# A change to a kernel

A Trainium2 kernel in raw Bass for eight cores. Each change is traced through the code before it is run; then its result is given, and at the end why.

## The inputs

From the reference program:

~~~python
kernel_name = 'mk_recurrent_d2_jaxref_1024_f71ae9'
~~~

The reference program's inputs, by name, type and shape, before any split over the cores:

~~~text
L0_attn_x: float32 [8, 2048, 1024]
L0_attn_Wz: float32 [1024, 1024]
L0_attn_bz: float32 [1024]
L0_attn_Wh: float32 [1024, 1024]
L0_attn_bh: float32 [1024]
L0_ffn_w_gate: int32 [3072, 1024]
L0_ffn_w_up: int32 [3072, 1024]
L0_ffn_w_down: int32 [1024, 3072]
L1_attn_W_qkv: float32 [3072, 1024]
L1_ffn_W_r: float32 [1024, 1024]
L1_ffn_W_k: float32 [1024, 1024]
L1_ffn_W_v: float32 [1024, 1024]
L1_ffn_mu_r: float32 [1024]
L1_ffn_mu_k: float32 [1024]
~~~

## The kernel

This version passes the check below. Parts that the changes do not touch are left out, as marked.

~~~python
import collections
import contextlib
import numpy as np
import ml_dtypes
import concourse.bass as bass
import concourse.mybir as mybir
from concourse.bass_utils import run_bass_kernel_spmd
F32 = mybir.dt.float32
BF16 = mybir.dt.bfloat16
F16 = mybir.dt.float16
I32 = mybir.dt.int32
AF = mybir.ActivationFunctionType
# ... lines 13 to 16 left out
NC8, NM, NT = 8, 24, 16
# ... lines 18 to 24 left out
XRK = X1 + 16384
TMP = XRK + 16384
WR = TMP + 8192
ZZ = WR + 8192
ST = ZZ + 10240
SQ = ST + 2048
SB = SQ + 2048
COLS = SB + 4608
KACT, WQ, WK = HB, HB + 8192, HB + 16384
PT, PB = (HB, HB + 8192, TMP), HB + 16384
XRH, XKH = (XRK, X1), (XRK + 8192, X1 + 8192)
WD = ZZ
HS = ZZ + 6144
GG = HS + 2048
MD, ACCX, ACCQ = SB, HS, ST
RS, TS, GO, AQK = GG, HS, ZZ, ZZ
VV, YY = X1, XRK
XC, GC = WR, WR + 4096
OUTC = [ZZ + 8192, ZZ + 9216, ST, ST + 1024]
TT, WX = XRK + 8192, XRK + 4096
SBUFS = [SB, SB + 1536, SB + 3072, TMP + 2048]
SBUFS1, P5S, P5S1 = SBUFS[:3] + [ZZ + 2048], [GG, GG + 1024], [ZZ + 4096, ZZ + 5120]
# ... lines 47 to 60 stand in the diff
        self.sem, self.table, self.known, self.step, self.n = sem, table, known, step, 0
    def did(self, *key):
        self.n += self.step
        self.table[key] = self.n
        return self.step
    def at(self, *key):
        return self.table[key] if self.known else self.table.get(key, 1)
# ... lines 68 to 71 left out
def emit(tables, known):
    nc = bass.Bass("TRN2", target_bir_lowering=False, dynamic_dma_scratch_size=8192)
    te, ve, se, po, sy = nc.tensor, nc.vector, nc.scalar, nc.gpsimd, nc.sync
    def din(name, shape, dt):
        return nc.dram_tensor(name, shape, dt, kind="ExternalInput").ap()
# ... lines 77 to 96 left out
    S = es.enter_context(nc.sbuf_tensor("S", [128, COLS], BF16))
    ones = es.enter_context(nc.sbuf_tensor("ones", [128, 128], BF16))
    ident = es.enter_context(nc.sbuf_tensor("ident", [128, 128], F16))
    CB = es.enter_context(nc.sbuf_tensor("CB", [128, 64], F32))
    BN = es.enter_context(nc.sbuf_tensor("BN", [128, 16 * 12], F32))
    MV = es.enter_context(nc.sbuf_tensor("MV", [128, 64], F32))
# ... lines 103 to 106 left out
    def hf16(col, n):
        return S[:, col:col + n].bitcast(F16)
    def fp(col, n):
        return S[:, col:col + 2 * n].bitcast(F32)
    def ps(b, n=512):
        return PS[:, b * 512:b * 512 + n]
# ... lines 113 to 116 left out
    def count(name, step=1):
# ... lines 118 to 120 left out
    tr, gate, up, down, zed, hid = [count("pe_" + n) for n in ("tr", "gate", "up", "down", "zed", "hid")]
    sums, kay, ar, vee, fold = [count("pe_" + n) for n in ("sums", "kay", "ar", "vee", "fold")]
    yproj, score, attn = [count("pe_" + n) for n in ("yproj", "score", "attn")]
    prod = count("pe_prod")
    eps_set, bn, aggr, vnorm, vcopy, htile = [count("v_" + n) for n in ("eps", "bn", "aggr", "norm", "copy", "htile")]
    nbz, zhalf, bterm, aterm, scan, carry = [count("v_" + n) for n in ("nbz", "zhalf", "bterm", "aterm", "scan", "carry")]
    sg, xone, allx, allq, hi, lo = [count("v_" + n) for n in ("sg", "xone", "allx", "allq", "hi", "lo")]
    mub, musq, var, cent, xnone = [count("v_" + n) for n in ("mub", "musq", "var", "cent", "xnone")]
    edf, emul, edge, mixr, mixk = [count("v_" + n) for n in ("edf", "emul", "edge", "mixr", "mixk")]
    gprod, ycopy, vvcopy, smax, nmax, omul, oadd = [
        count("v_" + n) for n in ("gprod", "ycopy", "vvcopy", "smax", "nmax", "omul", "oadd")]
    tee, wsum, mid, c22, kact1 = [count("v_" + n) for n in ("tee", "wsum", "mid", "c22", "kact")]
    amean, astat, anorm, acopy, sil = [count("a_" + n) for n in ("mean", "stat", "norm", "copy", "sil")]
    gsil, tanh, square, lnv, rstd1 = [count("a_" + n) for n in ("gsil", "tanh", "square", "lnv", "rstd1")]
    relu, kact, rtanh, gout, fcopy = [count("a_" + n) for n in ("relu", "kact", "rtanh", "gout", "fcopy")]
# ... lines 136 to 138 left out
    accx, accq, pcent, mdf = [count("p_" + n) for n in ("accx", "accq", "cent", "mdf")]
# ... lines 140 to 143 left out
    place = tables.setdefault("banks", {})
    before = {}
    wseq, ends, step = [], [], 0
    for h in range(2):
        for m in range(4):
            wseq += [("g", h, m), ("u", h, m)]
            ends += [step + PLAIN[h].index((m, 1))] * 2
        step += 8
        for i, (kind, _, p) in enumerate(UNITS[h]):
# ... lines 153 to 162 stand in the diff
    for o in range(NC8):
        wseq += [("v", 0, o), ("r", 0, o)]
        ends += [step + o, step + o]
    step += NC8
    wseq += [("k", 1, o) for o in range(4)]
    ends += [step + o for o in range(4)]
    step += 4
    for i, (kind, _, p) in enumerate(UNITS1):
        wseq += [(kind, 1, 2 * p), (kind, 1, 2 * p + 1)]
        ends += [step + i, step + i + 1]
    wpos = {key: k for k, key in enumerate(wseq)}
# ... lines 174 to 176 left out
    for k, (kind, _, _) in enumerate(wseq):
        q = min(range(12 if kind in "gu" else 8), key=lambda q: (holder[q], q))
        slots.append(q)
        held.append(holder[q])
        holder[q] = k
# ... lines 182 to 188 stand in the diff
        kind, h, i = wseq[k]
        if kind in "gu" and i < 4:
            return up.sem, up.at(h, i, 1)
        if (kind, h, i // 2) in ORDER:
            return prod.sem, prod.at(4 if i % 2 else 2, kind, h, i // 2)
        if kind in "zh":
            return hid.sem, hid.at(h, i, 1)
        return (kay.sem, kay.at(h, i)) if kind == "k" else (vee.sem, vee.at(h, i))
# ... lines 197 to 205 stand in the diff
        kind, h, p = u
        if kind == "V":
            return xn_sum(h, (3, 2, 1, 4)[n - 1], c)[:, p * 128:(p + 1) * 128]
        if n == 3 and kind != "y":
# ... lines 210 to 212 left out
        kind, h, p = u
# ... lines 214 to 218 left out
    def t_part(u, n, c):
        kind, h, _ = u
        if kind == "y":
            return xn_sum(0, n, c)
        if kind == "V":
            return bf(WVS + (n - 1) * 2048 + c * 512, 512)
# ... lines 225 to 231 stand in the diff
        kind, h, p = u
        if kind == "y":
            return [(2 * p + a, s) for a in range(2) for s in range(2)]
        if kind == "V":
            return [(8 * h + p + 4 * a, s) for a in range(2) for s in range(2)]
        return [(h, 2 * p + a, s) for a in range(2) for s in range(2)]
    def place_of(u, n):
        return place[(u, (0, 2, 3, 1)[n])]
# ... lines 240 to 254 stand in the diff
    def xb_tile(i):
        return hf16(XRK + (i % 4) * 1024, 1024)
    def normed(i):
        return (anorm.sem, anorm.at(i)) if i in ACT_NORMS else (vnorm.sem, vnorm.at(i))
    def xb_read(i):
        return (tr.sem, tr.at(i)) if i < 8 else (l_xn[i % 4].sem, l_xn[i % 4].at(i))
# ... lines 261 to 263 left out
        return (acopy.sem, acopy.at(i)) if i in ACT_COPIES else (vcopy.sem, vcopy.at(i))
    def xn_span(h, c, s):
        return hf16(XN + h * 8192 + c * 1024 + s * 512, 512)
    def xn_half(h):
        return chunks(hf16(XN + h * 8192, 8192), 8)
    def xn_tile(tt, c):
        return hf16(XN + (tt // 8) * 8192 + c * 1024 + (tt % 8) * 128, 128)
    def h_span(m, s):
# ... lines 272 to 277 stand in the diff
        return bf(HS + n * 512, 512)
    stats1 = [(fp(ST, 512), fp(ST + 1024, 512)), (fp(SQ, 512), fp(SQ + 1024, 512))]
    def on_pool(h, n):
        return h == 0 or n % 2 == 1
    def centring(h, n):
        s, q = n // 4, n % 4
        x = chunks(fp(X1 + q * 4096, 2048), 2)[:, :, s * 512:(s + 1) * 512]
        mu = stats1[s][0].rearrange("p (c j) -> p c j", c=1)
        return x, bass.broadcast_tensor_aps(x, mu)[1], chunks(fp(TMP + 4096 * (n % 2), 1024), 2)
# ... lines 287 to 294 left out
    def tensor():
        free = collections.deque((b, (l_id.sem, 16)) for b in range(8))
        def take(key, bank=None):
            b, old = next(x for x in free if bank in (None, x[0]))
# ... lines 299 to 312 left out
        def transpose(i):
            te.wait_ge(*normed(i))
            b, old = take(("tr", i))
# ... lines 316 to 324 left out
        def gate_up(h, m, s, other=None):
            k = wpos["g", h, m]
            te.wait_ge(*w_here(k))
            b, old = take(("g", h, m, s))
# ... lines 329 to 334 left out
            b, old = take(("u", h, m, s))
# ... lines 336 to 338 left out
        def unit_1(u):
            if u[0] == "y":
                te.wait_ge(fcopy.sem, fcopy.at(u[2] // 2, 7))
            elif u[0] == "V":
                te.wait_ge(l_wvt.sem, l_wvt.at(7))
            else:
                te.wait_ge(*w_here(wpos[u[0], u[1], 2 * u[2]]))
            _, old = take((u, 0))
            te.wait_ge(*old)
            if u == ("v", 1, 0):
                te.wait_ge(kact.sem, kact.at(1, 3))
            product((u, 0), True, [(a_tile(u, 0, c), b_span(u, c, 0)) for c in range(4)]).then_inc(prod.sem, prod.did(1, *u))
            take((u, 1))
            _, old = take((u, 2))
            te.wait_ge(*old)
            if u[0] == "V":
                te.wait_ge(tee.sem, tee.at("n", u[1], 3))
            else:
                te.wait_ge(wsum.sem, wsum.at(4, *u))
            te.wait_ge(*tee_here(u, 1))
            product((u, 2), True, [(s_slice(u, 1, c), t_part(u, 1, c)) for c in range(4)]).then_inc(
                prod.sem, prod.did(5, *u))
        def unit_2(u):
            te.wait_ge(seed1.sem, seed1.at(*u))
            if u == ("v", 1, 0):
                te.wait_ge(kact1.sem, kact1.at(1, 6, 1))
                te.wait_ge(kact.sem, kact.at(1, 7, 1))
            product((u, 0), False, [(a_tile(u, 0, 4 + c), b_span(u, 4 + c, 0)) for c in range(4)]).then_inc(
                prod.sem, prod.did(2, *u))
            give((u, 0), *block_read(u, 0))
            te.wait_ge(*tee_here(u, 2))
            product((u, 1), False, [(s_slice(u, 2, c), t_part(u, 2, c)) for c in range(4)]).then_inc(
                prod.sem, prod.did(6, *u))
        def unit_3(u):
            te.wait_ge(mid.sem, mid.at(*u))
            if u[0] != "V":
                te.wait_ge(wsum.sem, wsum.at(3, *u))
            te.wait_ge(*tee_here(u, 3))
            product((u, 1), False, [(s_slice(u, 3, c), t_part(u, 3, c)) for c in range(4)]).then_inc(
                prod.sem, prod.did(7, *u))
            take((u, 3))
            product((u, 2), False, [(s_slice(u, 4, c), b_span(u, 4 + c, 1)) for c in range(4)]).then_inc(prod.sem, prod.did(3, *u))
            give((u, 2), *block_read(u, 1))
        def unit_4(u):
            te.wait_ge(seed3.sem, seed3.at(*u))
            te.wait_ge(*tee_here(u, 4))
            product((u, 3), False, [(a_tile(u, 1, 4 + c), t_part(u, 4, c)) for c in range(4)]).then_inc(
                prod.sem, prod.did(4, *u))
            give((u, 1), *block_read(u, 3))
# ... lines 388 to 394 stand in the diff
            if m0 == 0:
                te.wait_ge(l_d[kd % 2].sem, l_d[kd % 2].at(kd))
                b, old = take(("d", h, e, s))
                te.wait_ge(*old)
            for m in range(m0, m1):
                if e == 0 and m == NM - 2:
                    te.wait_ge(htile.sem, htile.at(h, NM - 1, 1 - s))
                    te.wait_ge(htile.sem, htile.at(h, NM - 1, s))
                ins = te.matmul(ps(place["d", h, e, s]), bf(WD + (kd % 2) * 3072 + m * 128, 128), h_span(m, s),
                                start=(m == 0), stop=(m == NM - 1), skip_group_check=True)
            if m1 == NM:
                ins.then_inc(down.sem, down.did(h, e, s))
                give(("d", h, e, s), gsil.sem, gsil.at(h, e, s))
        def zed_hid(h, e):
            k = wpos["z", h, e]
            te.wait_ge(*w_here(k))
            te.wait_ge(*w_here(k + 1))
            for s in range(2):
                b, old = take(("z", h, e, s))
                give(("z", h, e, s), tanh.sem, tanh.at(h, e, s))
                te.wait_ge(*old)
                mms(b, [(w_tile(k, c), xn_span(h, c, s)) for c in range(NC8)]).then_inc(zed.sem, zed.did(h, e, s))
                b, old = take(("h", h, e, s))
                give(("h", h, e, s), bterm.sem, bterm.at(h, e, s))
                te.wait_ge(*old)
                mms(b, [(w_tile(k + 1, c), xn_span(h, c, s)) for c in range(NC8)]).then_inc(hid.sem, hid.did(h, e, s))
        def norm_sums(h, i):
            te.wait_ge(lo.sem, lo.at(h, i))
            for s in range(2):
                b, old = take(("sum", h, i, s))
# ... lines 425 to 428 left out
        def both_spans(key, k, col, done, *reader):
# ... lines 430 to 432 left out
            for s in range(2):
                b, old = take((*key, s), first + s)
# ... lines 435 to 439 left out
        def y_unit(e, q):
            te.wait_ge(fcopy.sem, fcopy.at(e // 4, 7))
            b, old = take(("Y", e, q))
# ... lines 443 to 464 left out
        def av_unit(q, dc, lo=0, hi=512):
# ... lines 466 to 469 left out
            b, old = take(("o", q, dc, lo))
# ... lines 471 to 483 left out
        for h in range(2):
# ... lines 485 to 493 left out
            us = UNITS[h]
            for i, u in enumerate(us):
                unit_1(u)
                if i:
                    unit_3(us[i - 1])
                unit_2(u)
                if i:
                    unit_4(us[i - 1])
            down_part(h, 0, 0, 0, 5)
            unit_3(us[-1])
            down_part(h, 0, 0, 5, 8)
# ... lines 505 to 512 stand in the diff
        te.wait_ge(mixk.sem, mixk.at(0, 7))
        for o in range(NC8):
            k = wpos["k", 0, o]
            te.wait_ge(*w_here(k))
            both_spans(("k", 0, o), k, XKH[0], kay, relu.sem, relu.at(0, o))
            if o in (2, 3):
                norm_sums(1, o - 2)
        for o in range(NC8):
# ... lines 521 to 523 left out
            both_spans(("r", 0, o), k + 1, XRH[0], ar, rtanh.sem, rtanh.at(0, o))
            te.wait_ge(kact.sem, kact.at(0, 7))
            both_spans(("v", 0, o), k, KACT, vee, gprod.sem, gprod.at(0, o))
        te.wait_ge(mixk.sem, mixk.at(1, 7))
        for o in range(4):
            k = wpos["k", 1, o]
            te.wait_ge(*w_here(k))
            both_spans(("k", 1, o), k, XKH[1], kay, relu.sem, relu.at(1, o))
# ... lines 532 to 541 left out
        for hf in range(2):
            for c in range(NC8):
                b, old = take(("f", hf, c))
# ... lines 545 to 575 left out
    def vector():
# ... lines 577 to 589 left out
        def copy(i):
            dst = xn_half(i // 8)[:, :, (i % 8) * 128:(i % 8 + 1) * 128]
# ... lines 592 to 597 left out
        def block_out(u, n):
            kind, h, _ = u
# ... lines 600 to 605 left out
            elif kind == "k" and n < 2:
                ve.wait_ge(relu.sem, relu.at(h, o, s))
                ve.tensor_mul(bf(KACT + o * 1024 + s * 512, 512), r_block(n), r_block(n)).then_inc(
                    kact1.sem, kact1.did(h, o, s))
            elif kind == "y" and n < 2:
                ve.wait_ge(*block_formed(u, n))
                ve.tensor_copy(bf(YY + blocks(u)[n][0] * 2048 + s * 512, 512), c).then_inc(
                    ycopy.sem, ycopy.did(*blocks(u)[n]))
            elif kind == "V" and n < 2:
                ve.wait_ge(*block_formed(u, n))
                ve.tensor_copy(bf(VV + blocks(u)[n][0] * 1024 + s * 512, 512), c).then_inc(
                    vvcopy.sem, vvcopy.did(*blocks(u)[n]))
            elif kind == "v":
                ve.wait_ge(rtanh.sem, rtanh.at(h, o, s))
                ve.wait_ge(*block_formed(u, n))
                ve.scalar_tensor_tensor(r_block(n), r_block(n), 1.0, c, ALU.add, ALU.mult).then_inc(
                    gprod.sem, gprod.did(h, o, s))
        def subtract(x, t, n, *key):
# ... lines 624 to 626 left out
            ve.tensor_sub(t[n - 1], a, b).then_inc(tee.sem, tee.did(*key))
        def x_tees(h, n):
            x = xn_half(h)
            t = [chunks(hf16(TT + i * 2048, 2048), 4) for i in range(4)]
            if n == 1:
# ... lines 632 to 638 stand in the diff
        def mix_tees(kind, n):
            x = chunks(bf({"k": XKH, "r": XRH}[kind][1], 8192), 8)
            t = [chunks(bf(TOF[kind] + i * 2048, 2048), 4) for i in range(4)]
            if n == 1:
                done = kay if kind == "k" else ar
                ve.wait_ge(done.sem, done.at(0, 7))
                ve.wait_ge(mixk.sem, mixk.at(1, 7))
            if n in (2, 4):
                ve.wait_ge(tee.sem, tee.at(kind, n // 2))
            subtract(x, t, n, kind, n)
        def kact_tees(n, c, m):
# ... lines 650 to 658 left out
            if n in (2, 4):
                ve.wait_ge(tee.sem, tee.at("v", 1, 0) if n == 2 else tee.at("v", 2, c // 2))
            a, b = {1: (lo[:, :, 512:1024], lo[:, :, 0:512]), 2: (hi[:, :, 512:1024], t[0]),
                    3: (hi[:, :, 512:1024], lo[:, :, 512:1024]), 4: (hi[:, :, 0:512], t[1])}[n]
            ve.tensor_sub(t[n - 1], a, b).then_inc(tee.sem, tee.did("v", n, c // 2))
# ... lines 664 to 672 left out
        def wv_tees(n):
# ... lines 674 to 679 left out
            if n in (2, 4):
                ve.wait_ge(tee.sem, tee.at("w", n // 2))
            a, b, op = {1: (lo[:, :, 0:512], lo[:, :, 512:1024], ALU.subtract), 2: (hi[:, :, 512:1024], t[0], ALU.subtract),
                        3: (hi[:, :, 512:1024], lo[:, :, 512:1024], ALU.add), 4: (hi[:, :, 0:512], t[1], ALU.subtract)}[n]
            ve.tensor_tensor(t[n - 1], a, b, op).then_inc(tee.sem, tee.did("w", n))
        def y_sums(u):
# ... lines 686 to 690 left out
            if p == 0:
                ve.wait_ge(prod.sem, prod.at(4, *UNITS1[-1]))
# ... lines 693 to 698 left out
        def s_sums(u):
            if u[0] == "V":
                return
            if u[0] == "y":
                y_sums(u)
                return
            kind, h, p = u
# ... lines 706 to 713 stand in the diff
            ve.tensor_sub(s_part(u, 2), s_part(u, 1), a[:, 0:512]).then_inc(wsum.sem, wsum.did(2, *u))
            ve.tensor_sub(b[:, 0:512], a[:, 0:512], b[:, 0:512]).then_inc(wsum.sem, wsum.did(3, *u))
            ve.wait_ge(wsum.sem, wsum.at(2, *u))
            ve.tensor_sub(s_part(u, 4), a[:, 512:1024], s_part(u, 2)).then_inc(wsum.sem, wsum.did(4, *u))
        def add_p5(u, last):
            if last:
                ve.wait_ge(seed3.sem, seed3.at(*u))
                ve.tensor_add(ps(place[(u, 1)]), p5_copy(u), ps(place[(u, 1)])).then_inc(c22.sem, c22.did(*u))
            else:
                ve.wait_ge(p5copy.sem, p5copy.at(*u))
                ve.wait_ge(prod.sem, prod.at(6, *u))
                ve.tensor_add(ps(place[(u, 2)]), p5_copy(u), ps(place[(u, 1)])).then_inc(mid.sem, mid.did(*u))
        def unit_period(us, i):
            if i:
                add_p5(us[i - 1], True)
                block_out(us[i - 1], 1)
                block_out(us[i - 1], 3)
            if i < len(us):
                block_out(us[i], 0)
                add_p5(us[i], False)
            if i:
                block_out(us[i - 1], 2)
            if i + 2 < len(us):
                s_sums(us[i + 2])
# ... lines 738 to 746 stand in the diff
            ve.tensor_add(fp(ACCQ, 1024), fp(ACCQ, 1024), fp(SQ, 1024)).then_inc(allq.sem, allq.did(h))
            ve.wait_ge(allq.sem, allq.at(h))
            high_low(h, 1, fp(ACCQ, 1024))
        def high_low(h, i, a):
# ... lines 751 to 768 stand in the diff
            init = 0.0 if h == 0 else CB[:, CAR + e:CAR + e + 1]
            ve.tensor_tensor_scan(zv, av, zv, init, ALU.mult, ALU.add).then_inc(scan.sem, scan.did(h, e))
            ve.wait_ge(scan.sem, scan.at(h, e))
            if h == 0:
                ve.tensor_copy(CB[:, CAR + e:CAR + e + 1], zv[:, 1023:1024]).then_inc(carry.sem, carry.did(e))
                ve.wait_ge(carry.sem, carry.at(e))
            ve.wait_ge(gsil.sem, gsil.at(h, e, 1))
            ve.tensor_mul(zv, zv, g).then_inc(sg.sem, sg.did(h, e))
            ve.wait_ge(sg.sem, sg.at(h, e))
            ve.wait_ge(l_xt[e].sem, l_xt[e].at(h, e))
            ve.tensor_add(x1_chunk(e), zv, x1_chunk(e)).then_inc(xone.sem, xone.did(h, e))
        def norm_mean(h):
            ve.wait_ge(lo.sem, lo.at(h, 1))
            for s in range(2):
                mu, rs = stats1[s]
                ve.wait_ge(sums.sem, sums.at(h, 0, s))
                ve.tensor_scalar(mu, ps(place["sum", h, 0, s]), 1.0 / D, None, ALU.mult).then_inc(mub.sem, mub.did(h, s))
# ... lines 786 to 794 left out
        def affine(h, n):
# ... lines 796 to 801 left out
            done = pcent if on_pool(h, n) else cent
# ... lines 803 to 809 left out
        def first_column(h):
            xf = xn_half(h)[:, :, 0:1]
            dst = [chunks(bf(o, 8192), 8)[:, :, 0:1] for o in (XRH[h], XKH[h])]
# ... lines 813 to 868 left out
        for h in range(2):
            for n, (m, s) in enumerate(PLAIN[h]):
# ... lines 871 to 873 left out
                if h == 0:
# ... lines 875 to 888 left out
                    elif n == 7:
                        x_tees(0, 3)
                        ve.wait_ge(l_cb.sem, 16)
                        ve.tensor_scalar(CB[:, NBZ:NBZ + 8], CB[:, 0:8], 0.5, None, ALU.mult).then_inc(nbz.sem, nbz.did())
# ... lines 893 to 901 left out
                elif n == 5:
                    s_sums(UNITS[1][1])
            for i in range(len(UNITS[h]) + 1):
                unit_period(UNITS[h], i)
                if h == 0 and i < 16:
                    if i % 2 == 0:
                        stats(8 + i // 2)
                    else:
# ... lines 910 to 918 stand in the diff
                        ve.wait_ge(prod.sem, prod.at(4, *UNITS[1][-1]))
                        first_column(0)
                        mix(0, 0)
# ... lines 922 to 930 left out
        for o in range(NC8):
# ... lines 932 to 938 left out
            ve.wait_ge(rtanh.sem, rtanh.at(0, o))
# ... lines 940 to 979 left out
    def scalar():
        def norm(i):
# ... lines 982 to 986 left out
            se.activation(xb_tile(i), x_tile(i), AF.Identity, scale=MV[:, 32 + i:33 + i],
                          bias=MV[:, 48 + i:49 + i]).then_inc(anorm.sem, anorm.did(i))
# ... lines 989 to 995 left out
        def copy(i):
            dst = xn_half(i // 8)[:, :, (i % 8) * 128:(i % 8 + 1) * 128]
# ... lines 998 to 1007 left out
        def block_out(u, n):
            kind, h, _ = u
            o, s = blocks(u)[n][-2:]
            c = ps(place_of(u, n))
            if kind == "g":
                se.wait_ge(*block_formed(u, n))
                old = before_unit(u, 1)
                se.wait_ge(htile.sem, htile.at(*(blocks(old)[n] if old else (h, *PLAIN[h][4 + n]))))
                se.activation(sil_slot(n), c, AF.Silu, scale=1.0 / 127.0).then_inc(sil.sem, sil.did(h, o, s))
            elif kind == "k":
                old = before_unit(u, 1)
# ... lines 1019 to 1030 left out
            elif kind == "r":
                se.wait_ge(*block_formed(u, n))
                if before_unit(u, 2)[0] == "r":
                    se.wait_ge(gout.sem, gout.at(*blocks(before_unit(u, 2))[n]))
                else:
                    se.wait_ge(*((kact.sem, kact.at(1, 7, n - 2)) if n >= 2 else (kact1.sem, kact1.at(1, 6, n))))
                se.activation(r_block(n), c, AF.Tanh, scale=0.5).then_inc(rtanh.sem, rtanh.did(h, o, s))
        def copy_out(u, n):
            kind, h, _ = u
            if kind in "yV" and n >= 2:
                o, s = blocks(u)[n]
                dst, done = (YY + o * 2048, yact) if kind == "y" else (VV + o * 1024, vact)
                se.wait_ge(*block_formed(u, n))
                se.activation(bf(dst + s * 512, 512), ps(place_of(u, n)), AF.Identity).then_inc(done.sem, done.did(o, s))
        def gate_out(u, n):
# ... lines 1046 to 1048 left out
            _, o, s = blocks(u)[n]
            se.wait_ge(gprod.sem, gprod.at(h, o, s))
            old = (o - 2, 1) if p else (6 + o, 0)
            se.wait_ge(s_g[o % 2].sem, s_g[o % 2].at(*old))
            se.activation(bf(GO + (o % 2) * 1024 + s * 512, 512), r_block(n), AF.Silu, scale=0.5).then_inc(
                gout.sem, gout.did(h, o, s))
        def unit_copies(u):
            se.wait_ge(prod.sem, prod.at(1, *u))
            se.wait_ge(*before[(u, 1)])
            se.activation(ps(place[(u, 1)]), ps(place[(u, 0)]), AF.Identity).then_inc(seed1.sem, seed1.did(*u))
# ... lines 1059 to 1065 stand in the diff
            se.wait_ge(prod.sem, prod.at(7, *u))
            se.wait_ge(*before[(u, 3)])
            se.activation(ps(place[(u, 3)]), ps(place[(u, 1)]), AF.Identity).then_inc(seed3.sem, seed3.did(*u))
        def unit_period(us, i):
            if i < len(us):
                unit_copies(us[i])
            if i:
                unit_seed(us[i - 1])
            if i >= 2:
                gate_out(us[i - 2], 2)
            if i:
                block_out(us[i - 1], 1)
            if i < len(us):
                block_out(us[i], 0)
            if i:
                block_out(us[i - 1], 3)
                copy_out(us[i - 1], 3)
                block_out(us[i - 1], 2)
                copy_out(us[i - 1], 2)
                gate_out(us[i - 1], 1)
                gate_out(us[i - 1], 3)
# ... lines 1087 to 1096 stand in the diff
                se.wait_ge(down.sem, down.at(h, e, s))
                if e >= 2 or h:
# ... lines 1099 to 1104 stand in the diff
                se.wait_ge(zed.sem, zed.at(h, e, s))
                if e >= 2 or h:
                    se.wait_ge(xone.sem, xone.at(*((h, e - 2) if e >= 2 else (0, 6 + e))))
                se.activation(av[:, s * 512:(s + 1) * 512], ps(place[("z", h, e, s)]), AF.Tanh, scale=0.5,
                              bias=CB[:, NBZ + e:NBZ + e + 1]).then_inc(tanh.sem, tanh.did(h, e, s))
        def norm_roots(h):
            for s in range(2):
                rs = stats1[s][1]
                se.wait_ge(var.sem, var.at(h, s))
                se.activation(rs, rs, AF.Ln, bias=CB[:, EPS:EPS + 1]).then_inc(lnv.sem, lnv.did(h, s))
            for s in range(2):
                rs = stats1[s][1]
                se.wait_ge(lnv.sem, lnv.at(h, s))
                se.activation(rs, rs, AF.Exp, scale=-0.5).then_inc(rstd1.sem, rstd1.did(h, s))
        def softmax(j):
# ... lines 1120 to 1125 left out
            if j == 0:
                se.wait_ge(prod.sem, prod.at(4, *UNITS2[-1]))
            se.activation(pb, sc, AF.Exp, scale=QSCALE, bias=mx(j, 2), accum_out=mx(j, 3)).then_inc(
# ... lines 1129 to 1134 left out
            se.activation(pb, sc, AF.Exp, scale=QSCALE, bias=nb).then_inc(exp2.sem, exp2.did(j))
# ... lines 1136 to 1143 left out
        for h in range(2):
            for n, (m, s) in enumerate(PLAIN[h]):
# ... lines 1146 to 1150 left out
                elif h == 0 and n == 0:
                    norm(5)
                elif h == 0 and n == 1:
                    copy(4)
                    copy(5)
                    norm(6)
                elif h == 0 and n == 2:
                    copy(6)
            for i in range(len(UNITS[h]) + 1):
# ... lines 1160 to 1167 stand in the diff
        def k_square(h, o):
            rt = fp(HS, 1024)
            b = place["k", h, o, 0]
            se.wait_ge(kay.sem, kay.at(h, o))
            if o:
                se.wait_ge(kact.sem, kact.at(h, o - 1))
            elif h:
                se.wait_ge(gout.sem, gout.at(0, 7))
                se.wait_ge(vee.sem, vee.at(0, 7))
            else:
                se.wait_ge(accq.sem, accq.at(1, 6))
            se.activation(rt, PS[:, b * 512:(b + 2) * 512], AF.Relu).then_inc(relu.sem, relu.did(h, o))
            se.wait_ge(relu.sem, relu.at(h, o))
# ... lines 1181 to 1187 left out
        for o in range(NC8):
            b = place["r", 0, o, 0]
            se.wait_ge(ar.sem, ar.at(0, o))
            if o:
                se.wait_ge(gprod.sem, gprod.at(0, o - 1))
# ... lines 1193 to 1217 left out
    def gpsimd():
        def root_of(i, n=1):
            v = MV[:, i * 2:(i + n) * 2].rearrange("p (t k) -> p t k", k=2)[:, :, 1:2]
            rs, half = [MV[:, o:o + n].rearrange("p (t k) -> p t k", k=1) for o in (32 + i, 56)]
            for q in range(i, i + n):
                if q == 2:
                    po.wait_ge(astat.sem, astat.at(q))
                else:
                    po.wait_ge(aggr.sem, aggr.at(q))
            po.tensor_scalar(rs, v, EPS_LN, None, ALU.add).then_inc(veps.sem, veps.did(i))
            po.wait_ge(veps.sem, veps.at(i))
            if i == 0:
                po.wait_ge(halves.sem, halves.at())
            root.did(i + n - 1)
            root.table[(i,)] = root.n
            po.tensor_tensor(rs, rs, half, ALU.pow).then_inc(root.sem, 1)
        def norm_bias(i):
            m, f = (MV[:, 60:61], 32.0) if i == 2 else (MV[:, i * 2:i * 2 + 1], -1.0)
            po.wait_ge(root.sem, root.at(i))
            po.tensor_scalar(MV[:, 48 + i:49 + i], m, MV[:, 32 + i:33 + i], f, ALU.mult, ALU.mult).then_inc(
                nbias0.sem, nbias0.did(i))
        def w_load(k):
# ... lines 1240 to 1246 stand in the diff
                w_load(k)
                k += 1
            return k
        def join_sums(h, e):
# ... lines 1251 to 1262 stand in the diff
            a, b, t = centring(h, n)
            po.wait_ge(mub.sem, mub.at(h, n // 4))
            po.wait_ge(sums.sem, sums.at(h, 1, 1))
            if n >= 2:
                po.wait_ge(xnone.sem, xnone.at(h, n - 2))
            po.tensor_tensor(t, a, b, ALU.subtract).then_inc(pcent.sem, pcent.did(h, n))
        def differ(h, c):
            if c > 7:
                return
            po.wait_ge(xnone.sem, xnone.at(h, 7))
            if c >= 2 or h:
                po.wait_ge(mixk.sem, mixk.at(*((h, c - 2) if c >= 2 else (0, 6 + c))))
            po.tensor_tensor(difference(c), xn_half(h)[:, c, 1:1024], xn_half(h)[:, c, 0:1023],
                             ALU.subtract).then_inc(mdf.sem, mdf.did(h, c))
        def d_load(k):
            if k >= 16:
                return
            if k >= 2:
                po.wait_ge(down.sem, down.at((k - 2) // 8, (k - 2) % 8, 1))
            po.dma_start(bf(WD + (k % 2) * 3072, 3072), wd[k % 8]).then_inc(l_d[k % 2].sem, l_d[k % 2].did(k))
        def late_load(i):
            if i < 16:
                dst, src = (WK, wkn) if i % 2 else (WQ, wqn)
                po.dma_start(bf(dst + (i // 2) * 1024, 1024), src[i // 2]).then_inc(
# ... lines 1287 to 1326 left out
        k, step = 8, 0
        for h in range(2):
            for n in range(8):
                if h == 0 and n == 7:
                    po.wait_ge(up.sem, up.at(0, 3, 1))
# ... lines 1332 to 1334 left out
                step += 1
            for i in range(len(UNITS[h]) + 1):
                if h == 1 and i < 16 and i % 2 == 0:
                    centre(0, i // 2)
                k = w_loads(k, step)
                if h == 0 and i < 16 and i % 2 == 0:
                    root_of(8 + i // 2)
                step += 1
# ... lines 1343 to 1353 stand in the diff
        po.wait_ge(hid.sem, hid.at(1, 7, 1))
        for o in range(NC8):
            if o >= 4:
                for n in (2 * (o - 4), 2 * (o - 4) + 1):
                    centre(1, n)
            k = w_loads(k, step)
            late_load(o)
            step += 1
# ... lines 1362 to 1373 left out
        po.wait_ge(prod.sem, prod.at(4, *UNITS1[-1]))
# ... lines 1375 to 1380 left out
    def sync():
# ... lines 1382 to 1397 left out
        for i in range(8, NT):
            dst = xn_half(1)[:, :, (i % 8) * 128:(i % 8 + 1) * 128]
# ... lines 1400 to 1419 left out
        def p_transpose(j):
# ... lines 1421 to 1426 left out
            dst = chunks(bf(PT[q % 3], 8192), 16)[:, :, i * 128:(i + 1) * 128]
# ... lines 1428 to 1499 left out
~~~

## The check

Each version is built for the chip and then run in the instruction-level simulator with its race detector on. The run must end, and the outputs must be finite and agree with the reference within bounds. A version can fail by a data race, a semaphore race, a deadlock, NaN or inf, wrong values, a read of memory that it has not written, or a refusal by the build. The simulator fills memory that was never written with NaN and refuses most reads of bytes that still belong to an earlier tile.

## Change 1, to the kernel above

~~~diff
--- before.py
+++ after.py
@@ -47,14 +47,16 @@
 SBUFS2, P5S2 = [ST + i * 2048 for i in range(4)], [GG, GG + 1024]
 TXN, WVS = (HB, HB + 8192), HB + 16384
 RB = [HS, HS + 1024, GG, GG + 1024]
-TOF = {"g": TT, "u": TT, "k": XRK + 8192, "r": XRK, "v": TMP}
+SBUFSZ, P5SZ, ACC0 = SBUFS[:3], [XRK, XRK + 1024], XRK + 2048
+TOF = {"g": TT, "u": TT, "z": TT, "h": TT, "k": XRK + 8192, "r": XRK, "v": TMP}
 HILO = [TMP + 4096 + i * 1024 for i in range(4)]
 NBZ, BH, MUR, MUK, EPS, CAR = 32, 8, 16, 24, 40, 48
 PLAIN = [[(m, s) for s in range(2) for m in range(4)], [(m, s) for m in range(4) for s in range(2)]]
 UNITS = [[(kind, h, p) for p in range(2, NM // 2) for kind in "gu"] for h in range(2)]
 UNITS1 = [("k", 1, p) for p in range(2, 4)] + [(kind, 1, p) for p in range(4) for kind in "rv"]
 UNITS2 = [("y", 0, p) for p in range(4)] + [("V", h, i) for h in range(2) for i in range(4)]
-ORDER = {u: i for us in (*UNITS, UNITS1, UNITS2) for i, u in enumerate(us)}
+UNITSZ = [(kind, 0, p) for p in range(3) for kind in "zh"]
+ORDER = {u: i for us in (*UNITS, UNITSZ, UNITS1, UNITS2) for i, u in enumerate(us)}
 ACT_NORMS, ACT_COPIES = (0, 1, 2, 4, 5, 6), (2, 4, 5, 6)
 class Count:
     def __init__(self, sem, table, known, step=1):
@@ -153,10 +155,15 @@
             wseq += [(kind, h, 2 * p), (kind, h, 2 * p + 1)]
             ends += [step + i, step + i + 1]
         step += len(UNITS[h]) + 1
-        for e in range(NC8):
+        if h == 0:
+            for p in range(3):
+                wseq += [(kind, 0, 2 * p + a) for kind in "zh" for a in range(2)]
+                ends += [step + p] * 4
+            step += 3
+        for e in range(6 - 6 * h, NC8):
             wseq += [("z", h, e), ("h", h, e)]
-            ends += [step + e, step + e]
-        step += NC8
+            ends += [step, step]
+            step += 1
     wseq += [("k", 0, o) for o in range(NC8)]
     ends += [step + o for o in range(NC8)]
     step += NC8
@@ -182,7 +189,7 @@
     def w_col(k):
         return WR + slots[k] * 1024 if slots[k] < 8 else WX + (slots[k] - 8) * 1024
     def w_tile(k, c):
-        return (hf16 if wseq[k][0] in "gu" else bf)(w_col(k) + c * 128, 128)
+        return (hf16 if wseq[k][0] in "guzh" else bf)(w_col(k) + c * 128, 128)
     def w_here(k):
         return l_w[slots[k]].sem, l_w[slots[k]].at(k)
     def w_used(k):
@@ -197,9 +204,9 @@
     def layer1(u):
         return u in UNITS1
     def s_part(u, n):
-        sets = SBUFS2 if u[0] == "y" else SBUFS1 if layer1(u) else SBUFS
-        col = sets[ORDER[u] % 4] + (0, 512, 1536, 1024)[n - 1]
-        return (hf16 if u[0] in "gu" else bf)(col, 512)
+        sets = SBUFS2 if u[0] == "y" else SBUFS1 if layer1(u) else SBUFSZ if u[0] in "zh" else SBUFS
+        col = sets[ORDER[u] % len(sets)] + (0, 512, 1536, 1024)[n - 1]
+        return (hf16 if u[0] in "guzh" else bf)(col, 512)
     def xn_sum(h, n, c):
         return hf16(TXN[h] + (n - 1) * 2048 + c * 512, 512)
     def s_slice(u, n, c):
@@ -225,7 +232,7 @@
         return (bf if layer1(u) else hf16)(TOF[kind] + (n - 1) * 2048 + c * 512, 512)
     def b_span(u, c, s):
         kind, h, _ = u
-        if kind in "guy":
+        if kind in "guyzh":
             return xn_span(h, c, s)
         return bf({"k": XKH[1], "r": XRH[1], "v": KACT, "V": TMP}[kind] + c * 1024 + s * 512, 512)
     def blocks(u):
@@ -240,15 +247,15 @@
     def block_formed(u, n):
         return (c22.sem, c22.at(*u)) if n == 3 else (prod.sem, prod.at(n + 2, *u))
     def block_read(u, n):
-        done = {"g": sil, "u": htile, "k": relu, "r": rtanh, "v": gprod,
+        done = {"g": sil, "u": htile, "k": relu, "z": tanh, "h": bterm, "r": rtanh, "v": gprod,
                 "y": yact if n >= 2 else ycopy, "V": vact if n >= 2 else vvcopy}[u[0]]
         return done.sem, done.at(*blocks(u)[n])
     def p5_copy(u):
-        return fp((P5S2 if u in UNITS2 else P5S1 if layer1(u) else P5S)[ORDER[u] % 2], 512)
+        return fp((P5S2 if u in UNITS2 else P5S1 if layer1(u) else P5SZ if u[0] in "zh" else P5S)[ORDER[u] % 2], 512)
     def r_block(n):
         return fp(RB[n], 512)
     def before_unit(u, n):
-        us = UNITS2 if u in UNITS2 else UNITS1 if layer1(u) else UNITS[u[1]]
+        us = UNITS2 if u in UNITS2 else UNITS1 if layer1(u) else UNITSZ if u[0] in "zh" else UNITS[u[1]]
         return us[ORDER[u] - n] if ORDER[u] >= n else None
     def x_tile(i):
         return fp(X1 + (i % 8) * 2048, 1024)
@@ -272,6 +279,8 @@
         return bf(HB + m * 1024 + s * 512, 512)
     def x1_chunk(e):
         return fp(X1 + e * 2048, 1024)
+    def square_col(h, e):
+        return ACCQ if e == 0 else HS if h == 0 and e % 2 == 0 else SQ
     def mx(j, i):
         return CB[:, 56 + (j % 2) * 4 + i:57 + (j % 2) * 4 + i]
     def sil_slot(n):
@@ -388,7 +397,8 @@
             give((u, 3), *block_read(u, 2))
         def tee_here(u, n):
             kind, h, _ = u
-            return tee.sem, tee.at(*{"g": ("x", h, n), "u": ("x", h, n), "k": (kind, n), "r": (kind, n),
+            return tee.sem, tee.at(*{"g": ("x", h, n), "u": ("x", h, n), "z": ("x", 0, n), "h": ("x", 0, n),
+                                     "k": (kind, n), "r": (kind, n),
                                      "v": ("v", n, int(n > 1)), "y": ("n", 0, n), "V": ("w", n)}[kind])
         def down_part(h, e, s, m0, m1):
             kd = h * 8 + e
@@ -505,8 +515,29 @@
             unit_4(us[-1])
             down_part(h, 0, 0, 8, NM)
             down_part(h, 0, 1, 0, NM)
-            zed_hid(h, 0)
-            for e in range(1, NC8):
+            if h:
+                zed_hid(h, 0)
+            else:
+                for p in range(3):
+                    z, hu = UNITSZ[2 * p:2 * p + 2]
+                    if p:
+                        down_part(0, 2 * p, 1, 0, NM)
+                    down_part(0, 2 * p + 1, 0, 0, NM)
+                    down_part(0, 2 * p + 1, 1, 0, NM)
+                    unit_1(z)
+                    unit_2(z)
+                    unit_1(hu)
+                    unit_3(z)
+                    unit_2(hu)
+                    unit_4(z)
+                    down_part(0, 2 * p + 2, 0, 0, 6)
+                    unit_3(hu)
+                    down_part(0, 2 * p + 2, 0, 6, 12)
+                    unit_4(hu)
+                    down_part(0, 2 * p + 2, 0, 12, NM)
+                down_part(0, 6, 1, 0, NM)
+                zed_hid(0, 6)
+            for e in range(1 if h else 7, NC8):
                 down_part(h, e, 0, 0, NM)
                 down_part(h, e, 1, 0, NM)
                 zed_hid(h, e)
@@ -632,7 +663,7 @@
                 for i in range(8 * h, 8 * h + 8):
                     ve.wait_ge(*xn_here(i))
                 if h:
-                    ve.wait_ge(prod.sem, prod.at(4, *UNITS[0][-1]))
+                    ve.wait_ge(prod.sem, prod.at(4, *UNITSZ[-1]))
             if n in (2, 4):
                 ve.wait_ge(tee.sem, tee.at("x", h, n // 2))
             subtract(x, t, n, "x", h, n)
@@ -706,8 +737,11 @@
             k = wpos[kind, h, 2 * p]
             a, b = [(bf if layer1(u) else hf16)(w_col(k + i), 1024) for i in range(2)]
             ve.wait_ge(*w_here(k + 1))
-            if before_unit(u, 4):
-                ve.wait_ge(prod.sem, prod.at(3, *before_unit(u, 4)))
+            old = before_unit(u, 3 if kind in "zh" else 4)
+            if old:
+                ve.wait_ge(prod.sem, prod.at(3, *old))
+            elif kind in "zh":
+                ve.wait_ge(prod.sem, prod.at(4, *UNITS[0][-1]))
             ve.tensor_add(s_part(u, 1), b[:, 0:512], b[:, 512:1024]).then_inc(wsum.sem, wsum.did(1, *u))
             ve.wait_ge(*w_here(k))
             ve.wait_ge(wsum.sem, wsum.at(1, *u))
@@ -738,9 +772,10 @@
         def last_sums(h):
             ve.wait_ge(xone.sem, xone.at(h, 7))
             ve.wait_ge(accx.sem, accx.at(h, 6))
-            ve.tensor_add(fp(TMP, 1024), fp(TMP, 1024), x1_chunk(7)).then_inc(allx.sem, allx.did(h))
+            acc = fp(TMP if h else ACC0, 1024)
+            ve.tensor_add(acc, acc, x1_chunk(7)).then_inc(allx.sem, allx.did(h))
             ve.wait_ge(allx.sem, allx.at(h))
-            high_low(h, 0, fp(TMP, 1024))
+            high_low(h, 0, acc)
         def last_squares(h):
             ve.wait_ge(square.sem, square.at(h, 7))
             ve.wait_ge(accq.sem, accq.at(h, 6))
@@ -751,18 +786,43 @@
             ve.tensor_copy(bf(HILO[2 * i], 1024), a).then_inc(hi.sem, hi.did(h, i))
             ve.wait_ge(hi.sem, hi.at(h, i))
             ve.tensor_sub(bf(HILO[2 * i + 1], 1024), a, bf(HILO[2 * i], 1024)).then_inc(lo.sem, lo.did(h, i))
+        def scan_bufs(e):
+            return fp(TMP + (e % 2) * 4096, 1024), fp(TMP + (e % 2) * 4096 + 2048, 1024)
+        def z_half(h, e, s):
+            av, zv = scan_bufs(e)
+            c0 = slice(s * 512, (s + 1) * 512)
+            ve.wait_ge(tanh.sem, tanh.at(h, e, s))
+            ve.tensor_scalar(zv[:, c0], av[:, c0], 0.5, 0.5, ALU.mult, ALU.add).then_inc(zhalf.sem, zhalf.did(h, e, s))
+        def b_term(h, e, s, bank):
+            zv = scan_bufs(e)[1]
+            c0 = slice(s * 512, (s + 1) * 512)
+            ve.wait_ge(zhalf.sem, zhalf.at(h, e, s))
+            ve.scalar_tensor_tensor(zv[:, c0], ps(bank), CB[:, BH + e:BH + e + 1], zv[:, c0],
+                                    ALU.add, ALU.mult).then_inc(bterm.sem, bterm.did(h, e, s))
+        def pair_terms(p):
+            z, hu = UNITSZ[2 * p:2 * p + 2]
+            add_p5(z, False)
+            z_half(0, 2 * p, 0)
+            add_p5(z, True)
+            add_p5(hu, False)
+            z_half(0, 2 * p, 1)
+            z_half(0, 2 * p + 1, 1)
+            z_half(0, 2 * p + 1, 0)
+            for n in (0, 1, 3, 2):
+                if n == 3:
+                    add_p5(hu, True)
+                ve.wait_ge(*block_formed(hu, n))
+                b_term(*blocks(hu)[n], place_of(hu, n))
         def scan_mix(h, e):
+            for s in range(2):
+                z_half(h, e, s)
+                ve.wait_ge(hid.sem, hid.at(h, e, s))
+                b_term(h, e, s, place["h", h, e, s])
+            scan_run(h, e)
+        def scan_run(h, e):
             g = bf(GG + (e % 2) * 1024, 1024)
-            av = fp(TMP + (e % 2) * 4096, 1024)
-            zv = fp(TMP + (e % 2) * 4096 + 2048, 1024)
-            for s in range(2):
-                c0 = slice(s * 512, (s + 1) * 512)
-                ve.wait_ge(tanh.sem, tanh.at(h, e, s))
-                ve.tensor_scalar(zv[:, c0], av[:, c0], 0.5, 0.5, ALU.mult, ALU.add).then_inc(zhalf.sem, zhalf.did(h, e, s))
-                ve.wait_ge(zhalf.sem, zhalf.at(h, e, s))
-                ve.wait_ge(hid.sem, hid.at(h, e, s))
-                ve.scalar_tensor_tensor(zv[:, c0], ps(place[("h", h, e, s)]), CB[:, BH + e:BH + e + 1], zv[:, c0],
-                                        ALU.add, ALU.mult).then_inc(bterm.sem, bterm.did(h, e, s))
+            av, zv = scan_bufs(e)
+            ve.wait_ge(bterm.sem, bterm.at(h, e, 0))
             ve.tensor_scalar(av, av, -0.5, 0.5 + EPS_A, ALU.mult, ALU.add).then_inc(aterm.sem, aterm.did(h, e))
             ve.wait_ge(aterm.sem, aterm.at(h, e))
             ve.wait_ge(bterm.sem, bterm.at(h, e, 1))
@@ -910,9 +970,18 @@
                         norm(8 + i // 2)
                 if h == 1 and i < 16 and i % 2:
                     affine(0, i // 2)
-            for e in range(NC8):
-                if h == 0 and e in (3, 4):
-                    for t in ((1, 2), (4, 3))[e - 3]:
+            if h == 0:
+                s_sums(UNITSZ[0])
+                s_sums(UNITSZ[1])
+                for p in range(3):
+                    pair_terms(p)
+                    for u in UNITSZ[2 * p + 2:2 * p + 4]:
+                        s_sums(u)
+                    scan_run(0, 2 * p)
+                    scan_run(0, 2 * p + 1)
+            for e in range(6 - 6 * h, NC8):
+                if h == 0:
+                    for t in ((1, 2), (4, 3))[e - 6]:
                         x_tees(1, t)
                 if h == 1:
                     if e == 0:
@@ -1059,7 +1128,7 @@
             se.wait_ge(prod.sem, prod.at(5, *u))
             if before_unit(u, 2):
                 se.wait_ge(c22.sem, c22.at(*before_unit(u, 2)))
-            elif u[1] and not layer1(u):
+            elif u in UNITS[1]:
                 se.wait_ge(sg.sem, sg.at(0, 7))
             se.activation(p5_copy(u), ps(place[(u, 2)]), AF.Identity).then_inc(p5copy.sem, p5copy.did(*u))
         def unit_seed(u):
@@ -1087,10 +1156,10 @@
             if i < len(us):
                 gate_out(us[i], 0)
         def norm_square(h, e):
-            dst = fp(ACCQ, 1024) if e == 0 else fp(SQ, 1024)
+            dst = fp(square_col(h, e), 1024)
             se.wait_ge(xone.sem, xone.at(h, e))
-            if e > 1:
-                se.wait_ge(accq.sem, accq.at(h, e - 1))
+            if e > 1 + (h == 0):
+                se.wait_ge(accq.sem, accq.at(h, e - 1 - (h == 0)))
             se.activation(dst, x1_chunk(e), AF.Square).then_inc(square.sem, square.did(h, e))
         def g_silu(h, e):
             for s in range(2):
@@ -1099,6 +1168,30 @@
                     se.wait_ge(sg.sem, sg.at(*((h, e - 2) if e >= 2 else (0, 6 + e))))
                 se.activation(bf(GG + (e % 2) * 1024 + s * 512, 512), ps(place[("d", h, e, s)]), AF.Silu,
                               scale=FSCALE).then_inc(gsil.sem, gsil.did(h, e, s))
+        def z_block(u, n):
+            _, e, s = blocks(u)[n]
+            se.wait_ge(*block_formed(u, n))
+            if e >= 2:
+                se.wait_ge(xone.sem, xone.at(0, e - 2))
+            se.activation(scan_av(e)[:, s * 512:(s + 1) * 512], ps(place_of(u, n)), AF.Tanh, scale=0.5,
+                          bias=CB[:, NBZ + e:NBZ + e + 1]).then_inc(tanh.sem, tanh.did(0, e, s))
+        def scan_av(e):
+            return fp(TMP + (e % 2) * 4096, 1024)
+        def z_pair(p):
+            z, hu = UNITSZ[2 * p:2 * p + 2]
+            g_silu(0, 2 * p)
+            if p:
+                norm_square(0, 2 * p - 2)
+                norm_square(0, 2 * p - 1)
+            g_silu(0, 2 * p + 1)
+            unit_copies(z)
+            z_block(z, 0)
+            unit_copies(hu)
+            unit_seed(z)
+            z_block(z, 1)
+            z_block(z, 3)
+            z_block(z, 2)
+            unit_seed(hu)
         def z_tanh(h, e):
             av = fp(TMP + (e % 2) * 4096, 1024)
             for s in range(2):
@@ -1160,8 +1253,13 @@
                 unit_period(UNITS[h], i)
             if h == 0:
                 se.wait_ge(nbz.sem, nbz.at())
-            for e in range(NC8):
+            if h == 0:
+                for p in range(3):
+                    z_pair(p)
+            for e in range(6 - 6 * h, NC8):
                 g_silu(h, e)
+                if h == 0 and e == 6:
+                    norm_square(0, 4)
                 if e:
                     norm_square(h, e - 1)
                 z_tanh(h, e)
@@ -1240,7 +1338,7 @@
             kind, h, i = wseq[k]
             if held[k] >= 0:
                 po.wait_ge(*w_used(held[k]))
-            dst = (hf16 if kind in "gu" else bf)(w_col(k), 1024)
+            dst = (hf16 if kind in "guzh" else bf)(w_col(k), 1024)
             po.dma_start(dst, wsrc[kind][i]).then_inc(l_w[slots[k]].sem, l_w[slots[k]].did(k))
         def w_loads(k, step):
             while k < len(wseq) and (ends[held[k]] if held[k] >= 0 else 4) <= step:
@@ -1251,12 +1349,13 @@
             po.wait_ge(xone.sem, xone.at(h, e))
             if e > 1:
                 po.wait_ge(accx.sem, accx.at(h, e - 1))
-            po.tensor_tensor(fp(TMP if e == 6 else ACCX, 1024), x1_chunk(0) if e == 1 else fp(ACCX, 1024), x1_chunk(e),
+            acc = ACCX if h else ACC0
+            po.tensor_tensor(fp(TMP if h and e == 6 else acc, 1024), x1_chunk(0) if e == 1 else fp(acc, 1024), x1_chunk(e),
                              ALU.add).then_inc(accx.sem, accx.did(h, e))
             po.wait_ge(square.sem, square.at(h, e))
             if e > 1:
                 po.wait_ge(accq.sem, accq.at(h, e - 1))
-            po.tensor_tensor(fp(ACCQ, 1024), fp(ACCQ, 1024), fp(SQ, 1024), ALU.add).then_inc(accq.sem, accq.did(h, e))
+            po.tensor_tensor(fp(ACCQ, 1024), fp(ACCQ, 1024), fp(square_col(h, e), 1024), ALU.add).then_inc(accq.sem, accq.did(h, e))
         def centre(h, n):
             if not on_pool(h, n):
                 return
@@ -1343,11 +1442,27 @@
             if h:
                 po.wait_ge(prod.sem, prod.at(4, *UNITS[1][-1]))
                 differ(0, 0)
-            for e in range(NC8):
+            if h == 0:
+                for p in range(3):
+                    if p == 2:
+                        join_sums(0, 1)
+                    d_load(2 * p + 2)
+                    if p == 2:
+                        join_sums(0, 2)
+                    d_load(2 * p + 3)
+                    k = w_loads(k, step)
+                    step += 1
+            for e in range(6 - 6 * h, NC8):
                 if h:
                     differ(0, e + 1)
+                elif e == 6:
+                    join_sums(0, 3)
+                else:
+                    join_sums(0, 5)
                 d_load(h * 8 + e + 2)
-                if e > 1:
+                if h == 0 and e == 6:
+                    join_sums(0, 4)
+                elif e > 1:
                     join_sums(h, e - 1)
                 k = w_loads(k, step)
                 step += 1
~~~

### Trace

1. Hunks in order.
 - Layout: new `SBUFSZ` (three sets in SB), `P5SZ = [XRK, XRK + 1024]`, `ACC0 = XRK + 2048`, `UNITSZ` (six units), and `TOF` entries for z and h.
 - Weight sequence: `wseq`/`ends` become three 4-tile pairs, then e = 6, 7.
 - dtype: z and h weight tiles become fp16.
 - Helpers: `s_part`, `b_span`, `block_read`, `p5_copy`, `before_unit`, `tee_here`, and the new `square_col`.
 - Tensor: units for h = 0, e < 6, and `zed_hid` for the rest.
 - Vector: `x_tees(1, ..)` moved to e = 6, 7; `s_sums` reuse waits; `last_sums` on ACC0; `pair_terms`, `scan_run`.
 - Scalar: `z_pair`, the `norm_square` wait, and a narrower p5 wait.
 - Pool: weight dtype, `join_sums` on ACC0 and `square_col`, and a new order.

2. Weight slots. k0-7 are the plain tiles and k8-47 the gu units, rotating over 12 slots, so k36-43 lie in slots 0-7.
 - Pair 0 is k48-51 in slots 0-3, holders 36-39.
 - Pair 1 is k52-55 in slots 4-7.
 - Pair 2 is k56-59 in slots 0-3, holders k48-51, end 29.
 - z6, h6, z7, h7 are k60-63 in slots 4-7, holders k52-55, end 30.
 Pool steps are 8..28 for the units, 29, 30, 31 for p, then 32, 33, which match `ends`. `w_used` for (z,0,0) is prod 2 or 4. For i = 6, (z,0,3) is not in `ORDER`, so `hid` serves. The order z 2p, z 2p+1, h 2p, h 2p+1 gives `s_sums` its k and k+1. Closed.

3. fp16 weights: `dst = (hf16 if kind in "guzh" else bf)`. The source declaration is left out. The DMA is issued by `po`, and the Trainium skill's DMA page allows a cast on GpSimd DMAs, so either source dtype is legal. The matmul then has fp16 on both sides. Closed.

4. Sum buffers. Three sets at stride 1536 hold offsets 0, 512 and 1024. u3 reuses set 0 after prod 3 of u0, u4 set 1 after u1, u5 set 2 after u2. The first three wait on prod 4 of `UNITS[0][-1]`. Closed.

5. PSUM banks, p = 0. After down(0,1,1) the queue is X4, u2, u1, u3, H(g00), X1(g01), X2(g10), X3(g11).
 - z takes X4, u2, u1; X4 returns on tanh(0,0).
 - h takes u3, H, X1, the last waiting on gsil(0,0,1), which `g_silu(0, 0)` issues before `unit_copies(z)`.
 - z3 takes X2(g10); scalar itself has issued that silu.
 - down(0,2,0) takes X3(g11); h3 takes X4 (tanh 0,0).
 - p = 1 starts with banks freed by pair 0's tanh and bterm, then takes gsil(0,2,..) banks for h.
 Could a tensor wait need a bterm of its own pair? No: each bterm bank is taken in the following pair. Closed.

6. Deadlock among engines.
 - Vector `add_p5(z, False)` needs p5copy z and prod 6 z. `z_half(0, 2p, 0)` needs tanh on block 0, whose bank is complete at prod 2. `add_p5(z, True)` needs seed3 z, which scalar issues after `unit_copies(hu)`; that needs prod 1 and 5 of hu, which tensor issues in `unit_1(hu)` before `unit_3(z)`.
 - Block order (2p,1), (2p+1,1), (2p+1,0) agrees between `z_block` and `z_half`.
 - Pool p = 2: join 1, d_load(6) waiting down(0,4,1), join 2, d_load(7). Scalar `norm_square(0, 3)` waits accq(0,1), which join 1 gives.
 - e = 6: `norm_square(0, 4)` waits accq 2 and `norm_square(0, 5)` accq 3; join 3 precedes d_load(8). e = 7: joins 5 and 6.
 No cycle.

7. Squares: e = 1, 3, 5, 7 use SQ, e = 2, 4, 6 use HS. Reuse waits accq(0, e-2), which covers the previous reader of the same buffer. The last HS reader is now accq(0,6); formerly it was accx(0,6). `norm_square(0, 7)` now waits only accq(0,5). Does the first half-1 silu into `sil_slot`, also HS, wait for accq(0,6)? Those scalar lines are left out. `k_square` guards HS with `accq.at(1, 6)`, so such a wait is plausible, but it stays open.

8. TT and TMP. z and h use the x tees of half 0; `x_tees(1, 1)` now waits prod 4 of `UNITSZ[-1]`, so TT is safe. `z_block` for e >= 2 waits xone(0, e-2) before writing av; zv is written by vector after its wait on that block's tanh, which scalar issues behind the same xone(0, e-2). Closed.

9. P5SZ and ACC0 lie in XRK .. XRK+4096. Who held those bytes? `xb_tile(i)` is `XRK + (i % 4) * 1024`, so tiles 12 and 13 occupy the two p5 buffers and tiles 14 and 15 occupy ACC0. For i >= 8 the reader is a DMA: `xb_read` gives `l_xn[i % 4]`, and sync loops `for i in range(8, NT)` into `xn_half(1)`. A norm that refills an xb tile needs only the read of tile i-4, so norms up to 15 would cover reads up to 11.

10. Which wait covers the DMA reads of 12..15? The printed one is in `x_tees(1, 1)`: `ve.wait_ge(*xn_here(i))` for i = 8..15. That formerly came at e == 3, and XRK was next rewritten by the mixes of half 1. It now comes at e == 6, after all three pairs.

11. The new writers come earlier. `unit_copies(z)` at p = 0 waits prod 5 and then, with no `before_unit(u, 2)` and u not in `UNITS[1]`, nothing more before writing `p5_copy(u)` at XRK. prod 5 of z rests on fp16 weights, `wsum` and tees of half 0; none touches l_xn 12. For ACC0, Pool waits xone(0,1) and accx, and xone rests on l_xt, a different semaphore. The Trainium skill says that only a DMA's full semaphore count means that its data has landed, and that completion is not FIFO per issuing engine. Elapsed time is long, but that is no ordering. Sync lines after the transposes are left out, so a wait on l_xn there passed on through l_xt cannot be excluded for ACC0 or p5; no printed line shows one.

12. Remaining: `ACC0` is read by `last_sums` after accx(0,6), and the mixes over XRK follow the statistics. The p5 buffers alternate under c22 of two units back. Both close.

13. Weighing: slots, banks, counts and engine order hold. The first fault met is scalar's p5 write at XRK against the transpose DMA reading xb tile 12. HS at the start of half 1 is a second, weaker doubt. The forecast is a data race, tempered by the unseen sync lines.

Verdict before the run: it fails with a data race (chance of passing: 42 in 100).

### Result

The version failed with a data race.

~~~text
RaceCondition: Single-core race (core 0)
WRITE(S) without proper synchronization with prior op READ(S) that updates s_l_xn0 to 32, but this WRITE only waited on s_l_xn0 >= 16. The prior op is SDMA packets on HWDGE queue of SP (qSPDynamicHW) engines 0,1,2,3,4,5,6,7,8,9,10,11,12,13,14,15 (#23 on engine 0).
Prior Instruction I-11541 :  SP DmaTransposeAnt out=[dt.float16@S_set+8704:[[109056, 128], [1024, 8], [1, 128]]] in=[dt.float16@S_set+57344:[[109056, 128], [1, 1024]]] tile_src_rows=16 tile_src_cols=128  update:S[s_l_xn0]+=16
Current Instruction I-9417 : ACT Activation out=[dt.float32@S_set+28672:[[54528, 128], [1, 512]]] in=[dt.float32@PS_set+2048:[[4096, 128], [1, 512]], 0, 1, 0] func=ActivationFunctionType.Identity  update:S[s_a_p5copy]++1
~~~

## Trying a fix

Step 11: `s_l_xn0` at 32 is transpose 12 (output column 8704, input 57344 = `XRK`), unawaited by the `p5copy` write. Tile 13 lies equally open under the second `P5SZ` buffer, and tiles 14 and 15 may under `ACC0`; step 7's shortened square wait may open `HS` too.

~~~diff
--- before.py
+++ after.py
@@ -1129,4 +1129,6 @@
             if before_unit(u, 2):
                 se.wait_ge(c22.sem, c22.at(*before_unit(u, 2)))
+            elif u in UNITSZ:
+                se.wait_ge(*xb_read(12 + ORDER[u]))
             elif u in UNITS[1]:
                 se.wait_ge(sg.sem, sg.at(0, 7))
@@ -1159,6 +1161,7 @@
             dst = fp(square_col(h, e), 1024)
             se.wait_ge(xone.sem, xone.at(h, e))
-            if e > 1 + (h == 0):
-                se.wait_ge(accq.sem, accq.at(h, e - 1 - (h == 0)))
+            lag = 1 + (h == 0 and e < 7)
+            if e > lag:
+                se.wait_ge(accq.sem, accq.at(h, e - lag))
             se.activation(dst, x1_chunk(e), AF.Square).then_inc(square.sem, square.did(h, e))
         def g_silu(h, e):
@@ -1351,4 +1354,7 @@
                 po.wait_ge(accx.sem, accx.at(h, e - 1))
             acc = ACCX if h else ACC0
+            if h == 0 and e == 1:
+                for i in (14, 15):
+                    po.wait_ge(*xb_read(i))
             po.tensor_tensor(fp(TMP if h and e == 6 else acc, 1024), x1_chunk(0) if e == 1 else fp(acc, 1024), x1_chunk(e),
                              ALU.add).then_inc(accx.sem, accx.did(h, e))
~~~

Each first writer of the four xb tiles now waits for the full count of that tile's transpose, and later writers follow it. The last square of half 0 again waits for `accq(0, 6)`, which Pool issues without needing that square. The transposes need only the norms done during the gate and up units, so no cycle is seen. A second race or deadlock resting on left-out lines remains the main risk. Chance of passing: 70 in 100.

The patched version passed the check.

The patched version was not run on a chip. The first hunk puts the missing wait before the write that the message names, and gives the second p5 buffer the same wait; the third hunk does this for `ACC0`. The second hunk, on the squares, adds a wait that the message does not ask for. Whether it was needed rests on left-out lines. The message names only tile 12, so "equally open" is an inference for tile 13 and a guess for tiles 14 and 15, as is what the transposes need; no hunk was tested alone.

## Why change 1 failed

The deciding rule, from the Trainium skill's page "DMA: Bandwidth & Descriptors", is that a DMA is known to have finished, its reads included, once its full semaphore count has arrived. A write over its source must be ordered after those reads. A count that covers an earlier transfer on the same semaphore says nothing about the next.

Before the change there was no p5 buffer or accumulator in `XRK`. The next printed writers of `XRK` to `XRK + 4096` after the transposes, the first column and the mixes of half 0, come after `x_tees(1, 1)`, which waits on `xn_here` for tiles 8 to 15. A chip has the same missing order, and an overtaken read would corrupt transposed data; how often is not run.

The trace in hindsight. Steps 9 to 11 decided it: the tile 12 overlap, the late `x_tees` wait and the unguarded first p5 copy. Step 9's "reads up to 11" agrees with the count that the write had waited for. Step 10 is false in "the mixes of half 1": `XRH = (XRK, X1)` puts half 0's mix in `XRK`, by `mix(0, 0)` after `UNITS[1]`; half 1 uses `X1`. Step 10 also relied on `xn_here`, left out. Step 11 credits the first `ACC0` write with an accx wait that it does not have: `join_sums` waits on accx only for e > 1, so at e = 1 `join_sums` itself waits only on `xone(0, 1)` before that write. Step 11's doubt over unseen sync lines is settled for p5; for `ACC0` it is not, since the message does not show that pair and the patched version waits there anyway. Step 7's `HS` doubt also stays open here: the scalar lines of the first half-1 silu are left out.

To carry over. When a change places new scratch over a buffer that earlier DMAs read, find what orders the first new write on each writing engine after each tile's DMA, such as a wait on its full semaphore count, made by that engine or passed on to it through another engine's semaphore. Look especially where the old covering wait has moved later.
